# A change to a kernel

A Trainium2 kernel in Tile for eight cores. Each change is traced through the code before it is run; then its result is given, and at the end why.

## The inputs

From the reference program:

~~~python
kernel_name = 'mk_xattn_ffn_d1_seqx_r8_bac557'
~~~

The reference program's inputs, by name, type and shape, before any split over the cores:

~~~text
x: bfloat16 [16, 56, 512]
ctx_4096: bfloat16 [16, 1500, 512]
L0_xattn_Wq: bfloat16 [512, 512]
L0_xattn_bq: bfloat16 [512]
L0_xattn_Wk: bfloat16 [512, 512]
L0_xattn_bk: bfloat16 [512]
L0_ffn_gate_w: bfloat16 [16, 512]
L0_ffn_bias: bfloat16 [16]
L0_ffn_Wg: bfloat16 [16, 256, 512]
L0_ffn_Wu: bfloat16 [16, 256, 512]
L0_ffn_Wd: bfloat16 [16, 512, 256]
L0_ffn_Sg: bfloat16 [256, 512]
L0_ffn_Su: bfloat16 [256, 512]
L0_ffn_Sd: bfloat16 [512, 256]
~~~

## The kernel

This version passes the check below.

~~~python
from concourse import bass, mybir
BF = mybir.dt.bfloat16
F32 = mybir.dt.float32
ACTF = mybir.ActivationFunctionType
ALU = mybir.AluOpType
AX = mybir.AxisListType
ENG = mybir.EngineType
GROUP = [list(range(8))]
SHARD = ("core_a", "core_b", "hbm")
T = 56
NT = 12
FULL = 11
REST = 92
EPS = 1e-5
def input_shard_spec():
    return {
        "x": (SHARD, None, None),
        "ctx_4096": (SHARD, None, None),
        "L0_ffn_Wg": (SHARD, None, None),
        "L0_ffn_Wu": (SHARD, None, None),
        "L0_ffn_Wd": (SHARD, None, None),
    }
def kernel(tc, ins, outs):
    nc = tc.nc
    out = outs[0]
    x, ctx = ins["x"], ins["ctx_4096"]
    Wq, bq, Wk = ins["L0_xattn_Wq"], ins["L0_xattn_bq"], ins["L0_xattn_Wk"]
    gw, gb = ins["L0_ffn_gate_w"], ins["L0_ffn_bias"]
    Wg, Wu, Wd = ins["L0_ffn_Wg"], ins["L0_ffn_Wu"], ins["L0_ffn_Wd"]
    Sg, Su, Sd = ins["L0_ffn_Sg"], ins["L0_ffn_Su"], ins["L0_ffn_Sd"]
    with tc.sbuf_pool(name="sb", bufs=1) as sb, tc.sbuf_pool(name="wk", bufs=3) as wk, \
            tc.psum_pool(name="ptr", bufs=4) as ptr, tc.psum_pool(name="ps", bufs=2) as pS, \
            tc.psum_pool(name="pc", bufs=2) as pC:
        def st(shape, dt, name):
            return sb.tile(shape, dt, name=name)
        def bank(pool, name, dt=F32):
            return pool.tile([128, 512 if dt == F32 else 1024], dt, name=name, tag="t")
        xall = [st([128, 8, 4, T], BF, f"xall{b}") for b in range(2)]
        cwall = [st([128, 8, T], BF, f"cwall{b}") for b in range(2)]
        recv0 = st([128, 8, 4, T], BF, "recv0")
        recv1 = [st([128, 8, 2, T], BF, f"recv1{h}") for h in range(2)]
        gat0 = st([T, 8, 512], BF, "gat0")
        gat1 = [st([T, 8, 256], BF, f"gat1{h}") for h in range(2)]
        nc.scalar.preload_act_table_set("natural_log_exp_and_others")
        epst = st([128, 1], F32, "epst")
        onesb = st([128, 128], BF, "onesb")
        meanb = st([128, 128], BF, "meanb")
        ident = st([128, 128], BF, "ident")
        hot = st([128, 16, 128], BF, "hot")
        bqz = st([128, 512], BF, "bqz")
        diag = [st([128, T], BF, f"diag{b}") for b in range(2)]
        scx = [st([T, 20], F32, f"scx{b}") for b in range(2)]
        nc.vector.memset(onesb[:], 1.0)
        nc.vector.memset(bqz[:], 0.0)
        nc.vector.memset(epst[:], EPS)
        nc.gpsimd.affine_select(out=ident[:], in_=onesb[:], pattern=[[-1, 128]], compare_op=ALU.is_equal, fill=0.0, base=0, channel_multiplier=1)
        nc.vector.memset(meanb[:], 1.0 / 512)
        nc.gpsimd.memset(hot[:], 1.0)
        for b in range(2):
            nc.vector.memset(diag[b][:], 0.0)
            nc.vector.memset(cwall[b][:], 0.0)
            nc.vector.memset(scx[b][:], 1e30)
        nc.gpsimd.affine_select(out=hot[:], in_=hot[:], pattern=[[-1, 16], [0, 128]], compare_op=ALU.is_equal, fill=0.0, base=0, channel_multiplier=1)
        sel = st([128, 2, 128], BF, "sel")
        pid = nc.gpsimd.partition_id()
        nc.gpsimd.tensor_copy(sel[:], hot[:, bass.ds(pid * 2, 2), :])
        xs = st([112, 512], BF, "xs")
        nc.sync.dma_start(out=xs[:], in_=x[:, :, :].rearrange("b t d -> (b t) d"))
        wq = st([128, 4, 512], BF, "wq")
        nc.sync.dma_start(out=wq[:], in_=Wq[:, :].rearrange("(k p) d -> p k d", p=128))
        wkk = st([128, 4, 512], BF, "wkk")
        nc.sync.dma_start(out=wkk[:], in_=Wk[:, :].rearrange("(k p) d -> p k d", p=128))
        cx = []
        for b in range(2):
            c = st([128, NT, 512], BF, f"cx{b}")
            main = ctx[b, 0:FULL * 128, :].rearrange("(p i) d -> p i d", i=FULL)
            r0 = FULL * 128
            for lo, hi in ((0, 3), (3, 5), (5, 7), (7, 9), (9, 11)):
                nc.sync.dma_start(out=c[:, lo + 1:hi + 1, :], in_=main[:, lo:hi, :])
                if lo == 0:
                    nc.sync.dma_start(out=c[0:80, 0, :], in_=ctx[b, r0:r0 + 80, :])
                    nc.sync.dma_start(out=c[80:92, 0, :], in_=ctx[b, r0 + 80:r0 + 92, :])
            cx.append(c)
        nc.scalar.dma_start(out=bqz[0:1, :], in_=bq[:].rearrange("(o d) -> o d", o=1))
        gws = st([16, 512], BF, "gws")
        nc.scalar.dma_start(out=gws[:], in_=gw[:, :])
        gbb = st([T, 16], BF, "gbb")
        nc.scalar.dma_start(out=gbb[:], in_=gb[:].rearrange("(o e) -> o e", o=1).to_broadcast((T, 16)))
        wraw = {}
        for e in range(2):
            for nm, w in (("g", Wg), ("u", Wu)):
                t = st([128, 2, 512], BF, f"w{nm}{e}")
                nc.sync.dma_start(out=t[:], in_=w[e].rearrange("(i p) h -> p i h", p=128))
                wraw[nm, e] = t
        for e in range(2):
            t = st([128, 4, 256], BF, f"wd{e}")
            nc.sync.dma_start(out=t[:], in_=Wd[e].rearrange("(k p) i -> p k i", p=128))
            wraw["d", e] = t
        for nm, w in (("g", Sg), ("u", Su)):
            t = st([128, 2, 512], BF, f"s{nm}")
            nc.sync.dma_start(out=t[:], in_=w[:, :].rearrange("(i p) h -> p i h", p=128))
            wraw[nm, 2] = t
        t = st([128, 4, 256], BF, "sd")
        nc.sync.dma_start(out=t[:], in_=Sd[:, :].rearrange("(k p) i -> p k i", p=128))
        wraw["d", 2] = t
        flip = [0]
        def evac(dst, src, on=None):
            flip[0] ^= 1
            if on == "v" or on is None and flip[0]:
                nc.vector.tensor_copy(dst, src)
            else:
                nc.scalar.copy(dst, src)
        def transposes(dst, srcs, rows=128, on=None):
            ps = bank(ptr, "tr", BF)
            v = ps[:, 0:len(srcs) * rows].rearrange("p (n r) -> p n r", r=rows)
            for i, s in enumerate(srcs):
                nc.tensor.transpose(v[:, i, :], s, ident[0:rows, 0:rows])
            evac(dst, v, on)
        with tc.collective(replica_groups=GROUP, sems=10, shared_outs=[
                xall[0][:], xall[1][:], cwall[0][0:16], cwall[1][0:16], recv0[:], recv1[0][:], recv1[1][:], gat0[:], gat1[0][:], gat1[1][:]]) as cc, \
                tc.manual_schedule(engines={ENG.PE, ENG.Activation, ENG.DVE}):
            sems = list(cc.sems)
            bs = st([112, 6], F32, "bs1")
            mv = st([112, 2], F32, "mv1")
            nc.vector.bn_stats(bs[:], xs[:])
            nc.vector.bn_aggr(mv[:], bs[:])
            rs = st([112, 1], F32, "rs1")
            nc.scalar.activation(rs[:], mv[:, 1:2], ACTF.Ln, bias=epst[0:112])
            nc.scalar.activation(rs[:], rs[:], ACTF.Exp, scale=-0.5)
            xn = st([112, 512], BF, "xn1")
            nc.vector.tensor_scalar(xn[:], xs[:], mv[:, 0:1], rs[:], ALU.subtract, ALU.mult)
            scr = bank(pC, "scr")
            def warm(n):
                for _ in range(n):
                    nc.tensor.matmul(scr[:], onesb[:], onesb[:].unsqueeze(1).to_broadcast((128, 4, 128)), start=True, stop=True)
            warm(5)
            xT = st([128, 4, 112], BF, "xT")
            transposes(xT[:], [xs[:, k * 128:(k + 1) * 128] for k in range(4)], 112, "s")
            warm(3)
            xnT = st([128, 4, 112], BF, "xnT1")
            transposes(xnT[:], [xn[:, k * 128:(k + 1) * 128] for k in range(4)], 112, "v")
            wqT = st([128, 4, 512], BF, "wqT")
            for d in range(4):
                transposes(wqT[:, :, d * 128:(d + 1) * 128], [wq[:, d, k * 128:(k + 1) * 128] for k in range(4)], on="vs"[d % 2])
            cT = [st([128, NT, 4, 128], BF, f"cT{b}") for b in range(2)]
            rows = [REST] + [128] * FULL
            def ctx_tile(b, j, on):
                r = rows[j]
                ps = bank(ptr, "tr", BF)
                v = ps[:, 0:512].rearrange("p (k r) -> p k r", k=4)
                for k in range(4):
                    nc.tensor.transpose(v[:, k, 0:r], cx[b][0:r, j, k * 128:(k + 1) * 128], ident[0:r, 0:r])
                evac(cT[b][:, j, :, 0:r], v[:, :, 0:r], on)
            def project(dst, w, src, bias, scale):
                for h in range(2):
                    P = bank(pC, "pq")
                    for d in (2 * h, 2 * h + 1):
                        o = P[:, (d % 2) * 112:(d % 2 + 1) * 112]
                        for k in range(4):
                            nc.tensor.matmul(o, w[:, k, d * 128:(d + 1) * 128], src[:, k, :], start=(k == 0), stop=(k == 3 and not bias))
                        if bias:
                            nc.tensor.matmul(o, bqz[:, d * 128:(d + 1) * 128], onesb[:, 0:112], start=False, stop=True)
                    v = P[:, 0:224].rearrange("p (k t) -> p k t", k=2)
                    if h == 0:
                        nc.vector.tensor_scalar(dst[:, 0:2], v, scale, None, ALU.mult)
                    else:
                        nc.scalar.activation(dst[:, 2:4], v, ACTF.Copy, scale=scale)
            qT = st([128, 4, 112], BF, "qT")
            project(qT, wqT, xnT, True, 1.0)
            ctx_tile(0, 1, "v")
            ctx_tile(0, 2, "s")
            ctx_tile(0, 3, "v")
            q2 = st([128, 4, 112], BF, "q2")
            project(q2, wkk, qT, False, 512.0 ** -0.5)
            S = {}
            pm = [[st([128, T], BF, f"pm{b}{h}") for h in range(2)] for b in range(2)]
            def score(b, *js):
                for j in js:
                    h = j // 6
                    first = j in (1, 6)
                    if first:
                        S[b, h] = bank(pS, f"S{b}{h}")
                    o = (j % 6) * T
                    for k in range(4):
                        nc.tensor.matmul(S[b, h][0:rows[j], o:o + T], cT[b][:, j, k, 0:rows[j]], q2[:, k, b * T:(b + 1) * T],
                                         start=(first and k == 0), stop=False, skip_group_check=True)
            def tile_max(b, h, lo, hi, dst):
                nc.vector.tensor_reduce(dst[:], S[b, h][:, lo * T:hi * T].rearrange("p (i t) -> p t i", t=T), AX.X, ALU.max)
            def max_first(b):
                tile_max(b, 0, 1, 6, pm[b][0])
                nc.vector.tensor_tensor(pm[b][0][0:REST], pm[b][0][0:REST], S[b, 0][0:REST, 0:T], ALU.max)
            def max_second(b):
                tile_max(b, 1, 0, 4, pm[b][1])
                nc.vector.tensor_tensor(pm[b][0][:], pm[b][0][:], pm[b][1][:], ALU.max)
            def max_third(b):
                tile_max(b, 1, 4, 6, pm[b][1])
                nc.vector.tensor_tensor(pm[b][0][:], pm[b][0][:], pm[b][1][:], ALU.max)
            def row_max(b):
                pt = bank(pC, "pt", BF)
                nc.tensor.transpose(pt[0:T, 0:128], pm[b][0][:], ident[:])
                mx = st([T, 1], F32, f"mx{b}")
                nc.vector.tensor_reduce(mx[:], pt[0:T, 0:128], AX.X, ALU.max)
                nc.vector.tensor_scalar(diag[b][0:T, :], ident[0:T, 0:T], mx[:], -1.0, ALU.mult, ALU.mult)
            at = [st([128, NT, T], BF, f"at{b}") for b in range(2)]
            def exps(b):
                d = diag[b][:].unsqueeze(1)
                S0, S1 = S[b, 0], S[b, 1]
                nc.tensor.matmul(S0[:, T:6 * T], onesb[:], d.to_broadcast((128, 5, T)), start=False, stop=False, skip_group_check=True)
                nc.tensor.matmul(S0[0:REST, 0:T], onesb[:, 0:REST], diag[b][:], start=False, stop=True, skip_group_check=True)
                nc.tensor.matmul(S1[:, 0:6 * T], onesb[:], d.to_broadcast((128, 6, T)), start=False, stop=True, skip_group_check=True)
                nc.scalar.activation(at[b][:, 1:6, :], S0[:, T:6 * T].rearrange("p (i t) -> p i t", t=T), ACTF.Exp)
                nc.scalar.activation(at[b][0:REST, 0, :], S0[0:REST, 0:T], ACTF.Exp)
                return nc.scalar.activation(at[b][:, 6:12, :], S1[:, 0:6 * T].rearrange("p (i t) -> p i t", t=T), ACTF.Exp)
            A = {}
            def attend(b, js):
                if 1 in js:
                    A[b] = bank(pC, f"A{b}")
                for j in js:
                    r = rows[j]
                    for dk in range(5):
                        lhs = cx[b][0:r, j, dk * 128:(dk + 1) * 128] if dk < 4 else onesb[0:r, :]
                        nc.tensor.matmul(A[b][:, dk * T:(dk + 1) * T], lhs, at[b][0:r, j, :], start=(j == 1 and dk == 0), stop=(j == 11 and dk == 4), skip_group_check=True)
            x2T = [st([128, 4, T], F32, f"x2T{b}") for b in range(2)]
            xn2 = [st([128, 4, T], BF, f"xn2{b}") for b in range(2)]
            xlo = [st([128, 4, T], BF, f"xlo{b}") for b in range(2)]
            sq = [st([128, 2, 4, T], BF, f"sq{b}") for b in range(2)]
            def residual(b):
                rc = st([128, T], F32, f"rc{b}")
                nc.vector.reciprocal(rc[:], A[b][:, 4 * T:5 * T])
                tmp = st([128, 4, T], F32, f"tmp{b}")
                nc.vector.tensor_tensor(tmp[:], A[b][:, 0:4 * T].rearrange("p (k t) -> p k t", k=4), rc[:].unsqueeze(1).to_broadcast((128, 4, T)), ALU.mult)
                nc.vector.tensor_tensor(x2T[b][:], tmp[:], xT[:, :, b * T:(b + 1) * T], ALU.add)
                nc.scalar.activation(sq[b][:, 1], x2T[b][:], ACTF.Square)
                nc.vector.tensor_copy(sq[b][:, 0], x2T[b][:])
            st2 = {}
            def norm2_stats(b):
                pst = bank(pC, f"pst{b}")
                for j in range(2):
                    for k in range(4):
                        nc.tensor.matmul(pst[:, j * T:(j + 1) * T], meanb[:], sq[b][:, j, k, :], start=(j == 0 and k == 0), stop=(j == 1 and k == 3), skip_group_check=True)
                st2[b] = pst
            def norm2_out(b, between=None):
                pst = st2[b]
                m2 = st([128, 2, T], F32, f"m2{b}")
                nc.vector.tensor_copy(m2[:], pst[:, 0:2 * T].rearrange("p (j t) -> p j t", j=2))
                mn = m2[:, 0]
                vr = st([128, T], F32, f"vr{b}")
                nc.vector.tensor_tensor(vr[:], mn, mn, ALU.mult)
                nc.vector.tensor_tensor(vr[:], m2[:, 1], vr[:], ALU.subtract)
                nc.vector.tensor_scalar(vr[:], vr[:], 0.0, None, ALU.max)
                nc.scalar.activation(vr[:], vr[:], ACTF.Ln, bias=epst[:])
                nc.scalar.activation(vr[:], vr[:], ACTF.Exp, scale=-0.5)
                xc = st([128, 4, T], F32, f"xc{b}")
                nc.vector.tensor_tensor(xc[:], x2T[b][:], mn.unsqueeze(1).to_broadcast((128, 4, T)), ALU.subtract)
                if between:
                    between()
                rstd = vr[:].unsqueeze(1).to_broadcast((128, 4, T))
                nc.vector.tensor_tensor(xn2[b][:], xc[:], rstd, ALU.mult)
                n = cc.remote_dma_broadcast_einops(xall[b][:], xn2[b][:], remote_sem=sems[b], repeat="R p k t -> S p R k t")
                cc.wait_inc(sems[b], n, acquire=[xall[b][:]])
                nc.vector.tensor_tensor(xc[:], xc[:], rstd, ALU.mult)
                nc.vector.tensor_tensor(xlo[b][:], xc[:], xn2[b][:], ALU.subtract)
            gwT = st([128, 4, 16], BF, "gwT")
            lgs = {}
            def gate_mm(b):
                lg = lgs[b] = bank(pC, f"lg{b}")
                for h, src in enumerate((xn2[b], xlo[b])):
                    for k in range(4):
                        nc.tensor.matmul(lg[0:T, 0:16], src[:, k, :], gwT[:, k, :], start=(h == 0 and k == 0), stop=(h == 1 and k == 3))
            def gate(b):
                lg = lgs[b]
                th = st([T, 16], F32, f"th{b}")
                sc = scx[b]
                if b == 0:
                    nc.scalar.activation(th[:], lg[0:T, 0:16], ACTF.Exp, scale=-1.0)
                    nc.vector.tensor_scalar(th[:], th[:], 1.0, None, ALU.add)
                    nc.vector.reciprocal(th[:], th[:])
                else:
                    nc.scalar.activation(th[:], lg[0:T, 0:16], ACTF.Tanh, scale=0.5)
                    nc.vector.tensor_scalar(th[:], th[:], 0.5, 0.5, ALU.mult, ALU.add)
                nc.vector.tensor_tensor(sc[:, 0:16], th[:], gbb[:], ALU.add)
                m8 = st([T, 8], F32, f"m8{b}")
                nc.vector.max(m8[:], sc[:, 0:16])
                nc.vector.memset(m8[:, 4:8], 1e30)
                rep = st([T, 20], F32, f"rep{b}")
                nc.vector.match_replace(rep[:], m8[:], sc[:], 0.0)
                w = st([T, 16], F32, f"w{b}")
                ws = st([T, 1], F32, f"ws{b}")
                nc.vector.scalar_tensor_tensor(w[:], sc[:, 0:16], 1.0, rep[:, 0:16], ALU.mult, ALU.subtract, accum_out=ws[:])
                nc.vector.tensor_scalar(ws[:], ws[:], 1e-20, None, ALU.add)
                nc.vector.reciprocal(ws[:], ws[:])
                cw = st([T, 16], BF, f"cw{b}")
                nc.vector.tensor_scalar(cw[:], w[:], ws[:], None, ALU.mult)
                return cw
            def send_cw(b, cw):
                ps = bank(pC, "cwt", BF)
                nc.tensor.transpose(ps[0:16, 0:T], cw[:], ident[0:T, 0:T])
                cwT = st([16, T], BF, f"cwT{b}")
                nc.vector.tensor_copy(cwT[:], ps[0:16, 0:T])
                n = cc.remote_dma_broadcast_einops(cwall[b][0:16], cwT[:], remote_sem=sems[2 + b], repeat="R p t -> S p R t")
                cc.wait_inc(sems[2 + b], n, acquire=[cwall[b][0:16]])
            wT = {}
            todo = []
            for e in range(3):
                for nm in ("g", "u"):
                    wT[nm, e] = st([128, 4, 256], BF, f"w{nm}T{e}")
                wT["d", e] = st([128, 2, 512], BF, f"wdT{e}")
            def w_in(on, nm, e, i):
                transposes(wT[nm, e][:, :, i * 128:(i + 1) * 128], [wraw[nm, e][:, i, k * 128:(k + 1) * 128] for k in range(4)], on=on)
            def w_out(on, e, i):
                transposes(wT["d", e][:, i, :].rearrange("p (k r) -> p k r", k=4), [wraw["d", e][:, k, i * 128:(i + 1) * 128] for k in range(4)], on=on)
            for e in range(2):
                for nm in ("g", "u"):
                    for i in range(2):
                        todo.append((w_in, (nm, e, i)))
            for e in range(2):
                for i in range(2):
                    todo.append((w_out, (e, i)))
            for nm in ("g", "u"):
                for i in range(2):
                    todo.append((w_in, (nm, 2, i)))
            for i in range(2):
                todo.append((w_out, (2, i)))
            def fill(n, on):
                for c in range(n):
                    f, a = todo.pop(0)
                    f(on[c % len(on)], *a)
            cwB = {}
            def spread_cw(b):
                for e in range(2):
                    P = bank(pC, "cwp")
                    nc.tensor.matmul(P[:, 0:448], sel[:, e, :], cwall[b][:].rearrange("p r t -> p (r t)"), start=True, stop=True)
                    t = wk.tile([128, 448], BF, name="cwB", tag=f"cwB{e}")
                    nc.scalar.copy(t[:], P[:, 0:448])
                    cwB[b, e] = t
            z = [st([128, 4, 448], BF, f"z{b}") for b in range(2)]
            pend = {}
            def unit_mm(b, e, i):
                G, U = bank(ptr, "G"), bank(pS, "U")
                for P, nm in ((G, "g"), (U, "u")):
                    for k in range(4):
                        nc.tensor.matmul(P[:, 0:448], wT[nm, e][:, k, i * 128:(i + 1) * 128], xall[b][:, :, k, :], start=(k == 0), stop=(k == 3))
                s = wk.tile([128, 448], BF, name="s", tag="s")
                nc.scalar.activation(s[:], G[:, 0:448], ACTF.Silu)
                t = wk.tile([128, 448], BF, name="t", tag="tt", bufs=4)
                nc.vector.tensor_tensor(t[:], U[:, 0:448], s[:], ALU.mult)
                pend[b, e, i] = t
            def unit_cw(b, e, i):
                nc.vector.tensor_tensor(z[b][:, e * 2 + i, :], pend[b, e, i][:], cwB[b, e][:], ALU.mult)
            def down(b, k, dst):
                D = bank(ptr, "D")
                for j in range(4):
                    nc.tensor.matmul(D[:, 0:448], wT["d", j // 2][:, j % 2, k * 128:(k + 1) * 128], z[b][:, j, :], start=(j == 0), stop=(j == 3))
                evac(dst, D[:, 0:448].rearrange("p (r t) -> p r t", t=T))
            zs = [st([128, 2, T], BF, f"zs{b}") for b in range(2)]
            def shared(b):
                P = bank(pC, "sh")
                for j, nm in enumerate(("g", "u")):
                    for i in range(2):
                        o = (j * 2 + i) * T
                        for k in range(4):
                            nc.tensor.matmul(P[:, o:o + T], wT[nm, 2][:, k, i * 128:(i + 1) * 128], xn2[b][:, k, :], start=(j == 0 and i == 0 and k == 0), stop=(j == 1 and i == 1 and k == 3), skip_group_check=True)
                s = st([128, 2 * T], BF, f"shs{b}")
                nc.scalar.activation(s[:], P[:, 0:2 * T], ACTF.Silu)
                nc.vector.tensor_tensor(zs[b][:].rearrange("p i t -> p (i t)"), P[:, 2 * T:4 * T], s[:], ALU.mult)
            fo = [st([T, 512], BF, f"fo{b}") for b in range(2)]
            def finish(b, k0, n, src):
                O = bank(pC, "O")
                for k in range(n):
                    for i in range(2):
                        nc.tensor.matmul(O[:, k * T:(k + 1) * T], wT["d", 2][:, i, (k0 + k) * 128:(k0 + k + 1) * 128], zs[b][:, i, :], start=(k == 0 and i == 0), stop=False, skip_group_check=True)
                for r in range(8):
                    nc.tensor.matmul(O[:, 0:n * T], ident[:], src[:, r].rearrange("p k t -> p (k t)"), start=False, stop=(r == 7), skip_group_check=True)
                f = st([128, n, T], BF, f"f{b}{k0}")
                nc.vector.tensor_tensor(f[:], O[:, 0:n * T].rearrange("p (k t) -> p k t", t=T), x2T[b][:, k0:k0 + n, :], ALU.add)
                return f
            def token_major(b, k0, n, f):
                ps = bank(pC, "ot", BF)
                for k in range(n):
                    nc.tensor.transpose(ps[0:T, k * 128:(k + 1) * 128], f[:, k, :], ident[:])
                nc.vector.tensor_copy(fo[b][:, k0 * 128:(k0 + n) * 128], ps[0:T, 0:n * 128])
            def gather(b, lo, dst, s):
                n = dst.shape[2]
                inc = cc.remote_dma_broadcast_einops(dst[:], fo[b][:, lo:lo + n], remote_sem=s, repeat="R p d -> S p R d")
                cc.wait_inc(s, inc, acquire=[dst[:]])
                nc.sync.dma_start(out=out.rearrange("(r b) t d -> b t r d", b=2)[b][:, :, lo:lo + n], in_=dst[:])
            transposes(gwT[:], [gws[:, k * 128:(k + 1) * 128] for k in range(4)], 16, "s")
            ctx_tile(0, 0, "v")
            ctx_tile(0, 4, "s")
            ctx_tile(0, 5, "v")
            score(0, 1, 2, 3, 0)
            ctx_tile(0, 6, "s")
            ctx_tile(0, 7, "v")
            score(0, 4, 5)
            ctx_tile(0, 8, "v")
            ctx_tile(0, 9, "s")
            max_first(0)
            score(0, 6, 7)
            ctx_tile(0, 10, "v")
            ctx_tile(0, 11, "s")
            score(0, 8, 9)
            max_second(0)
            score(0, 10, 11)
            max_third(0)
            ctx_tile(1, 1, "s")
            ctx_tile(1, 2, "s")
            row_max(0)
            ctx_tile(1, 3, "s")
            exps(0)
            ctx_tile(1, 0, "v")
            ctx_tile(1, 4, "v")
            ctx_tile(1, 5, "v")
            attend(0, (1, 2, 3, 4, 5, 0))
            ctx_tile(1, 6, "v")
            ctx_tile(1, 7, "s")
            attend(0, range(6, 12))
            ctx_tile(1, 8, "v")
            ctx_tile(1, 9, "s")
            residual(0)
            score(1, 1, 2, 3, 0, 4, 5)
            ctx_tile(1, 10, "s")
            ctx_tile(1, 11, "s")
            score(1, 6, 7, 8, 9)
            norm2_stats(0)
            score(1, 10, 11)
            max_first(1)
            fill(2, "s")
            norm2_out(0, (lambda: (max_second(1), max_third(1))))
            row_max(1)
            fill(4, "vs")
            exps(1)
            gate_mm(0)
            fill(2, "v")
            attend(1, (1, 2, 3, 4, 5, 0))
            cw = gate(0)
            fill(2, "s")
            attend(1, range(6, 12))
            send_cw(0, cw)
            fill(2, "s")
            residual(1)
            fill(4, "s")
            norm2_stats(1)
            norm2_out(1)
            nc.scalar.preload_act_table_set("silu_and_others")
            fill(2, "s")
            unit_mm(0, 0, 0)
            spread_cw(0)
            gate_mm(1)
            cw = gate(1)
            unit_cw(0, 0, 0)
            unit_mm(0, 0, 1)
            send_cw(1, cw)
            unit_cw(0, 0, 1)
            unit_mm(0, 1, 0)
            unit_cw(0, 1, 0)
            unit_mm(0, 1, 1)
            unit_cw(0, 1, 1)
            shared(0)
            spread_cw(1)
            part0 = st([128, 4, 8, T], BF, "part0")
            for k in range(4):
                down(0, k, part0[:, k])
            n = cc.remote_dma_broadcast_einops(recv0[:], part0[:], remote_sem=sems[4], rearrange="R p k S t -> S p R k t")
            cc.wait_inc(sems[4], n, acquire=[recv0[:]])
            for e in range(2):
                for i in range(2):
                    unit_mm(1, e, i)
                    unit_cw(1, e, i)
                    if (e, i) == (1, 0):
                        f = finish(0, 0, 4, recv0)
            token_major(0, 0, 4, f)
            gather(0, 0, gat0, sems[7])
            part1 = [st([128, 2, 8, T], BF, f"part1{h}") for h in range(2)]
            for h in range(2):
                for k in range(2):
                    down(1, 2 * h + k, part1[h][:, k])
                n = cc.remote_dma_broadcast_einops(recv1[h][:], part1[h][:], remote_sem=sems[5 + h], rearrange="R p k S t -> S p R k t")
                cc.wait_inc(sems[5 + h], n, acquire=[recv1[h][:]])
            shared(1)
            for h in range(2):
                f = finish(1, 2 * h, 2, recv1[h])
                token_major(1, 2 * h, 2, f)
                gather(1, h * 256, gat1[h], sems[8 + h])
~~~

## The check

Each version is built for the chip and then run in the instruction-level simulator with its race detector on. The run must end, and the outputs must be finite and agree with the reference within bounds. A version can fail by a data race, a semaphore race, a deadlock, NaN or inf, wrong values, a read of memory that it has not written, or a refusal by the build. The simulator fills memory that was never written with NaN and refuses most reads of bytes that still belong to an earlier tile. Tile gives a tile its slot at its first write; tiles of one tag take their slots in the order in which the code first writes them, while other ready work may be reordered; a deadlock over slots is found when the kernel is built.

## Change 1, to the kernel above

~~~diff
--- before.py
+++ after.py
@@ -1,6 +1,7 @@
 from concourse import bass, mybir
 BF = mybir.dt.bfloat16
 F32 = mybir.dt.float32
+I32 = mybir.dt.int32
 ACTF = mybir.ActivationFunctionType
 ALU = mybir.AluOpType
 AX = mybir.AxisListType
@@ -45,16 +46,16 @@
         epst = st([128, 1], F32, "epst")
         onesb = st([128, 128], BF, "onesb")
         meanb = st([128, 128], BF, "meanb")
+        meanf = st([128, 128], F32, "meanf")
         ident = st([128, 128], BF, "ident")
         hot = st([128, 16, 128], BF, "hot")
-        bqz = st([128, 512], BF, "bqz")
         diag = [st([128, T], BF, f"diag{b}") for b in range(2)]
         scx = [st([T, 20], F32, f"scx{b}") for b in range(2)]
         nc.vector.memset(onesb[:], 1.0)
-        nc.vector.memset(bqz[:], 0.0)
         nc.vector.memset(epst[:], EPS)
         nc.gpsimd.affine_select(out=ident[:], in_=onesb[:], pattern=[[-1, 128]], compare_op=ALU.is_equal, fill=0.0, base=0, channel_multiplier=1)
         nc.vector.memset(meanb[:], 1.0 / 512)
+        nc.gpsimd.memset(meanf[:], 1.0 / 512)
         nc.gpsimd.memset(hot[:], 1.0)
         for b in range(2):
             nc.vector.memset(diag[b][:], 0.0)
@@ -81,7 +82,8 @@
                     nc.sync.dma_start(out=c[0:80, 0, :], in_=ctx[b, r0:r0 + 80, :])
                     nc.sync.dma_start(out=c[80:92, 0, :], in_=ctx[b, r0 + 80:r0 + 92, :])
             cx.append(c)
-        nc.scalar.dma_start(out=bqz[0:1, :], in_=bq[:].rearrange("(o d) -> o d", o=1))
+        bqT = st([128, 4], BF, "bqT")
+        nc.scalar.dma_start(out=bqT[:], in_=bq[:].rearrange("(k p) -> p k", p=128))
         gws = st([16, 512], BF, "gws")
         nc.scalar.dma_start(out=gws[:], in_=gw[:, :])
         gbb = st([T, 16], BF, "gbb")
@@ -134,9 +136,7 @@
                 for _ in range(n):
                     nc.tensor.matmul(scr[:], onesb[:], onesb[:].unsqueeze(1).to_broadcast((128, 4, 128)), start=True, stop=True)
             warm(5)
-            xT = st([128, 4, 112], BF, "xT")
-            transposes(xT[:], [xs[:, k * 128:(k + 1) * 128] for k in range(4)], 112, "s")
-            warm(3)
+            warm(4)
             xnT = st([128, 4, 112], BF, "xnT1")
             transposes(xnT[:], [xn[:, k * 128:(k + 1) * 128] for k in range(4)], 112, "v")
             wqT = st([128, 4, 512], BF, "wqT")
@@ -151,27 +151,28 @@
                 for k in range(4):
                     nc.tensor.transpose(v[:, k, 0:r], cx[b][0:r, j, k * 128:(k + 1) * 128], ident[0:r, 0:r])
                 evac(cT[b][:, j, :, 0:r], v[:, :, 0:r], on)
-            def project(dst, w, src, bias, scale):
+            def project(dst, w, src, scale=None):
                 for h in range(2):
                     P = bank(pC, "pq")
                     for d in (2 * h, 2 * h + 1):
                         o = P[:, (d % 2) * 112:(d % 2 + 1) * 112]
                         for k in range(4):
-                            nc.tensor.matmul(o, w[:, k, d * 128:(d + 1) * 128], src[:, k, :], start=(k == 0), stop=(k == 3 and not bias))
-                        if bias:
-                            nc.tensor.matmul(o, bqz[:, d * 128:(d + 1) * 128], onesb[:, 0:112], start=False, stop=True)
+                            nc.tensor.matmul(o, w[:, k, d * 128:(d + 1) * 128], src[:, k, :], start=(k == 0), stop=(k == 3))
                     v = P[:, 0:224].rearrange("p (k t) -> p k t", k=2)
-                    if h == 0:
-                        nc.vector.tensor_scalar(dst[:, 0:2], v, scale, None, ALU.mult)
+                    o = dst[:, 2 * h:2 * h + 2]
+                    if scale is None:
+                        nc.vector.tensor_tensor(o, v, bqT[:, 2 * h:2 * h + 2].unsqueeze(2).to_broadcast((128, 2, 112)), ALU.add)
+                    elif h == 0:
+                        nc.vector.tensor_scalar(o, v, scale, None, ALU.mult)
                     else:
-                        nc.scalar.activation(dst[:, 2:4], v, ACTF.Copy, scale=scale)
+                        nc.scalar.activation(o, v, ACTF.Copy, scale=scale)
             qT = st([128, 4, 112], BF, "qT")
-            project(qT, wqT, xnT, True, 1.0)
+            project(qT, wqT, xnT)
             ctx_tile(0, 1, "v")
             ctx_tile(0, 2, "s")
             ctx_tile(0, 3, "v")
             q2 = st([128, 4, 112], BF, "q2")
-            project(q2, wkk, qT, False, 512.0 ** -0.5)
+            project(q2, wkk, qT, 512.0 ** -0.5)
             S = {}
             pm = [[st([128, T], BF, f"pm{b}{h}") for h in range(2)] for b in range(2)]
             def score(b, *js):
@@ -212,54 +213,67 @@
                 nc.scalar.activation(at[b][0:REST, 0, :], S0[0:REST, 0:T], ACTF.Exp)
                 return nc.scalar.activation(at[b][:, 6:12, :], S1[:, 0:6 * T].rearrange("p (i t) -> p i t", t=T), ACTF.Exp)
             A = {}
-            def attend(b, js):
-                if 1 in js:
-                    A[b] = bank(pC, f"A{b}")
-                for j in js:
-                    r = rows[j]
-                    for dk in range(5):
-                        lhs = cx[b][0:r, j, dk * 128:(dk + 1) * 128] if dk < 4 else onesb[0:r, :]
-                        nc.tensor.matmul(A[b][:, dk * T:(dk + 1) * T], lhs, at[b][0:r, j, :], start=(j == 1 and dk == 0), stop=(j == 11 and dk == 4), skip_group_check=True)
+            order = (1, 2, 3, 4, 5, 0, 6, 7, 8, 9, 10, 11)
             x2T = [st([128, 4, T], F32, f"x2T{b}") for b in range(2)]
+            xc = [st([128, 4, T], F32, f"xc{b}") for b in range(2)]
             xn2 = [st([128, 4, T], BF, f"xn2{b}") for b in range(2)]
             xlo = [st([128, 4, T], BF, f"xlo{b}") for b in range(2)]
-            sq = [st([128, 2, 4, T], BF, f"sq{b}") for b in range(2)]
-            def residual(b):
-                rc = st([128, T], F32, f"rc{b}")
-                nc.vector.reciprocal(rc[:], A[b][:, 4 * T:5 * T])
-                tmp = st([128, 4, T], F32, f"tmp{b}")
-                nc.vector.tensor_tensor(tmp[:], A[b][:, 0:4 * T].rearrange("p (k t) -> p k t", k=4), rc[:].unsqueeze(1).to_broadcast((128, 4, T)), ALU.mult)
-                nc.vector.tensor_tensor(x2T[b][:], tmp[:], xT[:, :, b * T:(b + 1) * T], ALU.add)
-                nc.scalar.activation(sq[b][:, 1], x2T[b][:], ACTF.Square)
-                nc.vector.tensor_copy(sq[b][:, 0], x2T[b][:])
-            st2 = {}
-            def norm2_stats(b):
-                pst = bank(pC, f"pst{b}")
-                for j in range(2):
-                    for k in range(4):
-                        nc.tensor.matmul(pst[:, j * T:(j + 1) * T], meanb[:], sq[b][:, j, k, :], start=(j == 0 and k == 0), stop=(j == 1 and k == 3), skip_group_check=True)
-                st2[b] = pst
-            def norm2_out(b, between=None):
-                pst = st2[b]
-                m2 = st([128, 2, T], F32, f"m2{b}")
-                nc.vector.tensor_copy(m2[:], pst[:, 0:2 * T].rearrange("p (j t) -> p j t", j=2))
-                mn = m2[:, 0]
-                vr = st([128, T], F32, f"vr{b}")
-                nc.vector.tensor_tensor(vr[:], mn, mn, ALU.mult)
-                nc.vector.tensor_tensor(vr[:], m2[:, 1], vr[:], ALU.subtract)
-                nc.vector.tensor_scalar(vr[:], vr[:], 0.0, None, ALU.max)
-                nc.scalar.activation(vr[:], vr[:], ACTF.Ln, bias=epst[:])
-                nc.scalar.activation(vr[:], vr[:], ACTF.Exp, scale=-0.5)
-                xc = st([128, 4, T], F32, f"xc{b}")
-                nc.vector.tensor_tensor(xc[:], x2T[b][:], mn.unsqueeze(1).to_broadcast((128, 4, T)), ALU.subtract)
-                if between:
-                    between()
-                rstd = vr[:].unsqueeze(1).to_broadcast((128, 4, T))
-                nc.vector.tensor_tensor(xn2[b][:], xc[:], rstd, ALU.mult)
+            sq = [st([128, 4, T], BF, f"sq{b}") for b in range(2)]
+            rc = [st([128, T], F32, f"rc{b}") for b in range(2)]
+            rstd = {}
+            def row_sums(b):
+                A[b, 0], A[b, 1] = bank(pC, f"A0{b}"), bank(pC, f"A1{b}")
+                for j in order:
+                    nc.tensor.matmul(A[b, 1][:, 2 * T:3 * T], onesb[0:rows[j], :], at[b][0:rows[j], j, :], start=(j == 1), stop=(j == 11), skip_group_check=True)
+            def attend(b, h):
+                for dk in range(2):
+                    for j in order:
+                        c0 = (2 * h + dk) * 128
+                        nc.tensor.matmul(A[b, h][:, dk * T:(dk + 1) * T], cx[b][0:rows[j], j, c0:c0 + 128], at[b][0:rows[j], j, :],
+                                         start=(dk == 0 and j == 1), stop=(dk == 1 and j == 11), skip_group_check=True)
+            def recip(b):
+                nc.vector.reciprocal(rc[b][:], A[b, 1][:, 2 * T:3 * T])
+            def residual(b, h):
+                o = x2T[b][:, 2 * h:2 * h + 2]
+                nc.vector.tensor_tensor(o, A[b, h][:, 0:2 * T].rearrange("p (k t) -> p k t", k=2), rc[b][:].unsqueeze(1).to_broadcast((128, 2, T)), ALU.mult)
+                nc.vector.tensor_tensor(o, o, xT[:, 2 * h:2 * h + 2, b * T:(b + 1) * T], ALU.add)
+            def mean_mm(b):
+                M = A[b, "m"] = bank(pC, f"M{b}")
+                for k in range(4):
+                    nc.tensor.matmul(M[:, 0:T], meanf[:], x2T[b][:, k, :], start=(k == 0), stop=(k == 3))
+            def center(b):
+                for h in range(2):
+                    o = xc[b][:, 2 * h:2 * h + 2]
+                    nc.vector.tensor_tensor(o, x2T[b][:, 2 * h:2 * h + 2], A[b, "m"][:, 0:T].unsqueeze(1).to_broadcast((128, 2, T)), ALU.subtract)
+                    nc.scalar.activation(sq[b][:, 2 * h:2 * h + 2], o, ACTF.Square)
+            def var_mm(b):
+                V = A[b, "v"] = bank(pC, f"V{b}")
+                for k in range(4):
+                    nc.tensor.matmul(V[:, 0:T], meanb[:], sq[b][:, k, :], start=(k == 0), stop=(k == 3))
+            def rstd_act(b):
+                r = st([128, T], F32, f"r{b}")
+                nc.scalar.activation(r[:], A[b, "v"][:, 0:T], ACTF.Ln, bias=epst[:])
+                nc.scalar.activation(r[:], r[:], ACTF.Exp, scale=-0.5)
+                rstd[b] = r[:].unsqueeze(1).to_broadcast((128, 4, T))
+            def rstd_newton(b):
+                v = st([128, T], F32, f"v{b}")
+                nc.vector.tensor_scalar(v[:], A[b, "v"][:, 0:T], EPS, None, ALU.add)
+                y = st([128, T], I32, f"y{b}")
+                h = st([128, T], F32, f"h{b}")
+                nc.vector.tensor_scalar(y[:], v[:].bitcast(I32), -0.5, float(0x5F3759DF), ALU.mult, ALU.add)
+                yf = y[:].bitcast(F32)
+                rstd[b] = yf.unsqueeze(1).to_broadcast((128, 4, T))
+                def step():
+                    nc.vector.tensor_tensor(h[:], yf, yf, ALU.mult)
+                    nc.vector.scalar_tensor_tensor(h[:], h[:], -0.5, v[:], ALU.mult, ALU.mult)
+                    nc.vector.scalar_tensor_tensor(yf, h[:], 1.5, yf, ALU.add, ALU.mult)
+                return step
+            def normed(b):
+                nc.vector.tensor_tensor(xn2[b][:], xc[b][:], rstd[b], ALU.mult)
                 n = cc.remote_dma_broadcast_einops(xall[b][:], xn2[b][:], remote_sem=sems[b], repeat="R p k t -> S p R k t")
                 cc.wait_inc(sems[b], n, acquire=[xall[b][:]])
-                nc.vector.tensor_tensor(xc[:], xc[:], rstd, ALU.mult)
-                nc.vector.tensor_tensor(xlo[b][:], xc[:], xn2[b][:], ALU.subtract)
+                nc.gpsimd.tensor_tensor(xc[b][:], xc[b][:], rstd[b], ALU.mult)
+                nc.gpsimd.tensor_tensor(xlo[b][:], xc[b][:], xn2[b][:], ALU.subtract)
             gwT = st([128, 4, 16], BF, "gwT")
             lgs = {}
             def gate_mm(b):
@@ -271,13 +285,8 @@
                 lg = lgs[b]
                 th = st([T, 16], F32, f"th{b}")
                 sc = scx[b]
-                if b == 0:
-                    nc.scalar.activation(th[:], lg[0:T, 0:16], ACTF.Exp, scale=-1.0)
-                    nc.vector.tensor_scalar(th[:], th[:], 1.0, None, ALU.add)
-                    nc.vector.reciprocal(th[:], th[:])
-                else:
-                    nc.scalar.activation(th[:], lg[0:T, 0:16], ACTF.Tanh, scale=0.5)
-                    nc.vector.tensor_scalar(th[:], th[:], 0.5, 0.5, ALU.mult, ALU.add)
+                nc.scalar.activation(th[:], lg[0:T, 0:16], ACTF.Tanh, scale=0.5)
+                nc.vector.tensor_scalar(th[:], th[:], 0.5, 0.5, ALU.mult, ALU.add)
                 nc.vector.tensor_tensor(sc[:, 0:16], th[:], gbb[:], ALU.add)
                 m8 = st([T, 8], F32, f"m8{b}")
                 nc.vector.max(m8[:], sc[:, 0:16])
@@ -331,24 +340,29 @@
                     P = bank(pC, "cwp")
                     nc.tensor.matmul(P[:, 0:448], sel[:, e, :], cwall[b][:].rearrange("p r t -> p (r t)"), start=True, stop=True)
                     t = wk.tile([128, 448], BF, name="cwB", tag=f"cwB{e}")
-                    nc.scalar.copy(t[:], P[:, 0:448])
+                    nc.scalar.activation(t[:], P[:, 0:448], ACTF.Copy, scale=0.5)
                     cwB[b, e] = t
             z = [st([128, 4, 448], BF, f"z{b}") for b in range(2)]
             pend = {}
             def unit_mm(b, e, i):
-                G, U = bank(ptr, "G"), bank(pS, "U")
+                G, U = bank(ptr, "G"), bank(ptr, "U")
                 for P, nm in ((G, "g"), (U, "u")):
                     for k in range(4):
                         nc.tensor.matmul(P[:, 0:448], wT[nm, e][:, k, i * 128:(i + 1) * 128], xall[b][:, :, k, :], start=(k == 0), stop=(k == 3))
-                s = wk.tile([128, 448], BF, name="s", tag="s")
-                nc.scalar.activation(s[:], G[:, 0:448], ACTF.Silu)
+                s = wk.tile([128, 448], F32, name="s", tag="s")
+                nc.scalar.activation(s[:], G[:, 0:448], ACTF.Tanh, scale=0.5)
+                pend[b, e, i] = (G, U, s)
+            def unit_gu(b, e, i):
+                G, U, s = pend[b, e, i]
                 t = wk.tile([128, 448], BF, name="t", tag="tt", bufs=4)
-                nc.vector.tensor_tensor(t[:], U[:, 0:448], s[:], ALU.mult)
+                a = wk.tile([128, 448], BF, name="a", tag="ta", bufs=2)
+                nc.vector.scalar_tensor_tensor(a[:], s[:], 1.0, G[:, 0:448], ALU.add, ALU.mult)
+                nc.vector.tensor_tensor(t[:], U[:, 0:448], a[:], ALU.mult)
                 pend[b, e, i] = t
             def unit_cw(b, e, i):
                 nc.vector.tensor_tensor(z[b][:, e * 2 + i, :], pend[b, e, i][:], cwB[b, e][:], ALU.mult)
             def down(b, k, dst):
-                D = bank(ptr, "D")
+                D = bank(pS, "D")
                 for j in range(4):
                     nc.tensor.matmul(D[:, 0:448], wT["d", j // 2][:, j % 2, k * 128:(k + 1) * 128], z[b][:, j, :], start=(j == 0), stop=(j == 3))
                 evac(dst, D[:, 0:448].rearrange("p (r t) -> p r t", t=T))
@@ -360,9 +374,11 @@
                         o = (j * 2 + i) * T
                         for k in range(4):
                             nc.tensor.matmul(P[:, o:o + T], wT[nm, 2][:, k, i * 128:(i + 1) * 128], xn2[b][:, k, :], start=(j == 0 and i == 0 and k == 0), stop=(j == 1 and i == 1 and k == 3), skip_group_check=True)
-                s = st([128, 2 * T], BF, f"shs{b}")
-                nc.scalar.activation(s[:], P[:, 0:2 * T], ACTF.Silu)
-                nc.vector.tensor_tensor(zs[b][:].rearrange("p i t -> p (i t)"), P[:, 2 * T:4 * T], s[:], ALU.mult)
+                s = st([128, 2 * T], F32, f"shs{b}")
+                a = st([128, 2 * T], F32, f"sha{b}")
+                nc.scalar.activation(s[:], P[:, 0:2 * T], ACTF.Tanh, scale=0.5)
+                nc.vector.scalar_tensor_tensor(a[:], s[:], 1.0, P[:, 0:2 * T], ALU.add, ALU.mult)
+                nc.vector.scalar_tensor_tensor(zs[b][:].rearrange("p i t -> p (i t)"), P[:, 2 * T:4 * T], 0.5, a[:], ALU.mult, ALU.mult)
             fo = [st([T, 512], BF, f"fo{b}") for b in range(2)]
             def finish(b, k0, n, src):
                 O = bank(pC, "O")
@@ -384,7 +400,6 @@
                 inc = cc.remote_dma_broadcast_einops(dst[:], fo[b][:, lo:lo + n], remote_sem=s, repeat="R p d -> S p R d")
                 cc.wait_inc(s, inc, acquire=[dst[:]])
                 nc.sync.dma_start(out=out.rearrange("(r b) t d -> b t r d", b=2)[b][:, :, lo:lo + n], in_=dst[:])
-            transposes(gwT[:], [gws[:, k * 128:(k + 1) * 128] for k in range(4)], 16, "s")
             ctx_tile(0, 0, "v")
             ctx_tile(0, 4, "s")
             ctx_tile(0, 5, "v")
@@ -402,69 +417,97 @@
             max_second(0)
             score(0, 10, 11)
             max_third(0)
+            xT = st([128, 4, 112], BF, "xT")
+            transposes(xT[:], [xs[:, k * 128:(k + 1) * 128] for k in range(4)], 112, "s")
             ctx_tile(1, 1, "s")
+            row_max(0)
             ctx_tile(1, 2, "s")
-            row_max(0)
-            ctx_tile(1, 3, "s")
+            transposes(gwT[:], [gws[:, k * 128:(k + 1) * 128] for k in range(4)], 16, "s")
             exps(0)
+            ctx_tile(1, 3, "v")
             ctx_tile(1, 0, "v")
-            ctx_tile(1, 4, "v")
-            ctx_tile(1, 5, "v")
-            attend(0, (1, 2, 3, 4, 5, 0))
-            ctx_tile(1, 6, "v")
-            ctx_tile(1, 7, "s")
-            attend(0, range(6, 12))
+            row_sums(0)
+            attend(0, 0)
+            recip(0)
+            attend(0, 1)
+            residual(0, 0)
+            ctx_tile(1, 4, "s")
+            ctx_tile(1, 5, "s")
+            residual(0, 1)
+            score(1, 1, 2, 3, 0)
+            mean_mm(0)
+            center(0)
+            ctx_tile(1, 6, "s")
+            score(1, 4, 5)
+            var_mm(0)
+            rstd_act(0)
+            nc.scalar.preload_act_table_set("exp_and_others")
+            max_first(1)
+            ctx_tile(1, 7, "v")
+            normed(0)
             ctx_tile(1, 8, "v")
-            ctx_tile(1, 9, "s")
-            residual(0)
-            score(1, 1, 2, 3, 0, 4, 5)
-            ctx_tile(1, 10, "s")
+            ctx_tile(1, 9, "v")
+            score(1, 6, 7)
+            ctx_tile(1, 10, "v")
             ctx_tile(1, 11, "s")
-            score(1, 6, 7, 8, 9)
-            norm2_stats(0)
+            score(1, 8, 9)
+            fill(2, "sv")
+            max_second(1)
+            gate_mm(0)
             score(1, 10, 11)
-            max_first(1)
+            max_third(1)
+            fill(2, "sv")
+            row_max(1)
+            unit_mm(0, 0, 0)
+            exps(1)
+            cw = gate(0)
+            unit_gu(0, 0, 0)
+            fill(2, "v")
+            row_sums(1)
+            recip(1)
+            attend(1, 0)
+            send_cw(0, cw)
+            attend(1, 1)
+            residual(1, 0)
+            residual(1, 1)
+            unit_mm(0, 0, 1)
+            unit_gu(0, 0, 1)
+            mean_mm(1)
+            center(1)
+            spread_cw(0)
+            unit_cw(0, 0, 0)
             fill(2, "s")
-            norm2_out(0, (lambda: (max_second(1), max_third(1))))
-            row_max(1)
-            fill(4, "vs")
-            exps(1)
-            gate_mm(0)
-            fill(2, "v")
-            attend(1, (1, 2, 3, 4, 5, 0))
-            cw = gate(0)
-            fill(2, "s")
-            attend(1, range(6, 12))
-            send_cw(0, cw)
-            fill(2, "s")
-            residual(1)
+            var_mm(1)
+            step = rstd_newton(1)
+            step()
+            unit_mm(0, 1, 0)
+            step()
+            unit_cw(0, 0, 1)
+            step()
+            normed(1)
+            unit_gu(0, 1, 0)
             fill(4, "s")
-            norm2_stats(1)
-            norm2_out(1)
-            nc.scalar.preload_act_table_set("silu_and_others")
-            fill(2, "s")
-            unit_mm(0, 0, 0)
-            spread_cw(0)
+            unit_mm(0, 1, 1)
+            unit_cw(0, 1, 0)
+            unit_gu(0, 1, 1)
             gate_mm(1)
             cw = gate(1)
-            unit_cw(0, 0, 0)
-            unit_mm(0, 0, 1)
-            send_cw(1, cw)
-            unit_cw(0, 0, 1)
-            unit_mm(0, 1, 0)
-            unit_cw(0, 1, 0)
-            unit_mm(0, 1, 1)
             unit_cw(0, 1, 1)
-            shared(0)
-            spread_cw(1)
             part0 = st([128, 4, 8, T], BF, "part0")
+            fill(6, "s")
             for k in range(4):
                 down(0, k, part0[:, k])
+                if k == 1:
+                    send_cw(1, cw)
             n = cc.remote_dma_broadcast_einops(recv0[:], part0[:], remote_sem=sems[4], rearrange="R p k S t -> S p R k t")
             cc.wait_inc(sems[4], n, acquire=[recv0[:]])
+            shared(0)
             for e in range(2):
                 for i in range(2):
                     unit_mm(1, e, i)
+                    unit_gu(1, e, i)
+                    if (e, i) == (0, 0):
+                        spread_cw(1)
                     unit_cw(1, e, i)
                     if (e, i) == (1, 0):
                         f = finish(0, 0, 4, recv0)
~~~

### Trace

1. Hunks in order.
 - Adds `I32`, an fp32 `meanf`, and `bqT` [128,4] in place of `bqz`.
 - Moves the `xT` transposes later and makes `warm(3)` `warm(4)`.
 - `project` adds the bias on DVE and drops its bias matmul.
 - `attend` becomes `row_sums` plus `attend(b, h)`, using two pC banks per batch (`A[b,0]`, `A[b,1]`) instead of one.
 - The residual and norm split into `recip`, `residual(b,h)`, `mean_mm`, `center`, `var_mm`, `rstd_act`/`rstd_newton` and `normed`. `xlo` moves to GpSimd.
 - The gate uses Tanh for both batches.
 - `spread_cw` scales by 0.5. `unit_mm` takes G and U from ptr, with a new `unit_gu`. `down` uses pS. `shared` uses Tanh.
 - The main sequence is reordered, including `gwT`, `fill`, `send_cw` and the table preloads.

2. Bias. `bqT` is filled by `bq[:].rearrange("(k p) -> p k", p=128)`, so element [p,k] is bq[128k+p], the row that `project` holds in column block d=k. For h=1 the slice 2:4 matches d=2,3. The DVE add has one PSUM input and one SBUF input, which the Trainium skill allows. The transfer uses 2-byte runs, which is slow but is not shown to be illegal.

3. Accumulation in `A[b,1]`. `row_sums` starts at j=1 and writes columns 112:168. `attend(b,1)` later starts with dk=0, j=1, which clears the bank's bits but not its data, as the Trainium skill's PSUM page states. The sums in 112:168 are complete by then and are not written again. For dk=1, j=1, the bits of 56:112 are clear, so that matmul overwrites and the later ones add. This closes.

4. Weight fills. `todo` holds 8 + 4 + 4 + 2 = 18 items. The new calls take 2, 2, 2, 2, 4 and 6, which is 18. `unit_mm(0,0,0)` follows four items: g0 and u0, both halves. `unit_mm(0,1,0)` follows eight, which brings in g1 and u1. `down(0,...)` follows all eighteen, and `shared(0)` comes after that. No weight is read early.

5. Scales. `unit_gu` forms (tanh(g/2)+1)·g·u, which is twice silu(g)·u, and `cwB` carries 0.5. `shared` multiplies by 0.5 itself. The gate's 0.5·tanh+0.5 is a sigmoid. Tanh is in `exp_and_others`, loaded after batch 0's Ln, and batch 1 takes its root by Newton steps. Those start from `0x5F3759DF` minus half the integer pattern. The fp32 ALU loses only low bits there, and three steps repair that. Values agree.

6. ptr (4) and pS (2). `unit_mm(0,0,0)` takes G and U, read by `unit_gu(0,0,0)` before any further `fill`. `unit_mm(0,1,0)` takes two, read by `unit_gu(0,1,0)` before `fill(4)`. At most two remain held when the next transposes come. In pS, S00 and S01 are last read by `exps(0)` before `score(1, 1, 2, 3, 0)` writes S10, and the D tiles follow `exps(1)`. Both close.

7. pC (2 slots, all with `tag="t"`), first part. `row_max(0)` writes pt, and DVE releases it. `row_sums(0)` writes A[0,1] and `attend(0,0)` writes A[0,0]: two held. No other pC tile is written before `residual(0,0)` and `residual(0,1)`, which precede `mean_mm(0)`. M0 is read by `center(0)` and V0 by `rstd_act(0)`, both before `gate_mm(0)` writes lg0. `row_max(1)` writes pt1 and releases it in its own DVE reduce. lg0 is read by the Tanh in `gate(0)`. Two slots suffice through here.

8. pC, batch 1. The lines are `row_sums(1)`, `recip(1)`, `attend(1, 0)`, `send_cw(0, cw)`, `attend(1, 1)`, `residual(1, 0)`, `residual(1, 1)`. Is a slot free for `ps = bank(pC, "cwt", BF)`?
 - `row_sums(1)` first writes A[1,1], whose later accessors are `recip(1)`, `attend(1,1)` and `residual(1,1)`.
 - `attend(1,0)` first writes A[1,0], whose last reader is `residual(1,0)`.
 - The transpose in `send_cw(0)` then makes a third tile, cwt, with both slots held.

9. Which slot can free first? A[1,1] needs `attend(1,1)`, behind the cwt transpose on PE. A[1,0] needs the multiply of `residual(1,0)` on DVE. The code fixes orders by `tc.manual_schedule(engines={ENG.PE, ENG.Activation, ENG.DVE})`. In DVE order `nc.vector.tensor_copy(cwT[:], ps[0:16, 0:T])` stands before that multiply, and it waits for the cwt transpose. The cycle is: transpose waits for the slot, the slot for `residual(1,0)`, `residual(1,0)` for the copy ahead of it on DVE, and the copy for the transpose.

10. Could a lazy slot break the cycle? Slots are given at first write. All three first writes are on PE in the order A[1,1], A[1,0], cwt, so laziness moves nothing. Could lg0 or pt1 be miscounted? Both are already released, so the count is exactly two held plus one wanted. Only moving `residual(1,0)` ahead of the DVE copy would help, and the manual schedule names DVE. The old sequence had one A bank per batch, so A1 plus cwt fitted in two.

11. Later pC users. M1 is read by `center(1)` before `spread_cw(0)` writes its two cwp banks, each released by an ACT copy. V1, lg1, the second cwt, sh and O each find a slot. No second cycle appears. The GpSimd operands (`xc`, `rstd`, `xn2`, `xlo`) are all in SBUF, so the PSUM ban is not met.

12. Weighing. The arithmetic, fill counts and accumulation flags hold. The one fault is three simultaneous pC tiles at `send_cw(0, cw)` with two slots, the freeing reader being behind the dependent copy on an ordered engine. It does not depend on timing, and it would be met while the kernel is built, before any value is computed. The forecast is a slot deadlock.

Verdict before the run: it deadlocks (chance of passing: 7 in 100).

### Result

The version deadlocked.

~~~text
concourse.bass_interp.DeadlockException: Deadlock detected!
Tile cwt_824 (needed by I-825, InstMatmult from kernel.py::306) is waiting for a slot of tag 't' of pool 'pc' (bufs=2); all of that tag's slots are held by A01_785, A11_786.
If the tiles on a line above must be live at the same time, raise bufs= for their tag or give some of them another tag.
Core 0, ins I-827, InstTensorCopy from kernel.py::308 deadlocked waiting for instruction I-825, InstMatmult from kernel.py::306 to complete in instruction I-827
Core 0, ins I-828, InstRemoteDMABroadcastHostgenTriggerAnt from kernel.py::309 deadlocked waiting for instruction I-827, InstTensorCopy from kernel.py::308 to complete in instruction I-828
Core 0, ins I-829, InstRemoteWaitInc from kernel.py::310 deadlocked waiting for instruction I-828, InstRemoteDMABroadcastHostgenTriggerAnt from kernel.py::309 to complete in instruction I-829
Core 0, ins I-830, InstMatmult from kernel.py::232 deadlocked waiting for instruction I-825, InstMatmult from kernel.py::306 to start in instruction I-830
Core 0, ins I-831, InstMatmult from kernel.py::232 deadlocked waiting for instruction I-830, InstMatmult from kernel.py::232 to start in instruction I-831
Core 0, ins I-832, InstMatmult from kernel.py::232 deadlocked waiting for instruction I-831, InstMatmult from kernel.py::232 to start in instruction I-832
Core 0, ins I-836, InstMatmult from kernel.py::232 deadlocked waiting for inst
~~~

## Trying a fix

Steps 8 and 9 found this fault: cwt_824, first written by I-825, finds A01_785 and A11_786 holding both slots of tag 't' in pool 'pc', and I-827 is the copy ahead of `residual(1, 0)`. Sending after that residual lets A[1,0] go first.

~~~diff
--- before.py
+++ after.py
@@ -467,7 +467,7 @@
             recip(1)
             attend(1, 0)
-            send_cw(0, cw)
             attend(1, 1)
             residual(1, 0)
+            send_cw(0, cw)
             residual(1, 1)
             unit_mm(0, 0, 1)
~~~

The last reader of A[1,0] now stands before the cwt copy on DVE and needs only `attend(1, 0)`, so its slot frees for the transpose. `residual(1, 1)` then frees A[1,1]. The send still precedes `spread_cw(0)`, and no tile or space is added. The remaining risk is a fault hidden by the deadlock, such as a race around the GpSimd work or wrong values from the Newton start or the tanh forms. Chance of passing: 82 in 100.

The patched version passed the check.

The run confirms the cure; the patched version was not run on a chip. It gives up starting the cwt transpose and its broadcast before `attend(1, 1)`. Sending before `row_sums(1)` is another place, untested. "needs only `attend(1, 0)`" is false: the multiply also reads `rc` from `recip(1)`.

## Why change 1 failed

The rule, from the message and Tile's slot handling: a tile needs a free slot of its tag at its first write, so the access that is to free that slot must not itself wait, through data or through a fixed engine order, for that write.

The kernel before the change had one A bank per batch, so the A tile of batch 1 and cwt filled the two slots and neither waited for the other's slot.

On a chip. The build stops while the instructions are being ordered, so no program exists and nothing reaches a chip.

The trace in hindsight. The forecast was right, by the right cause; steps 8 and 9 decided it.

Step 10 is false in "Only moving `residual(1,0)` ahead of the DVE copy would help". That move is what the patched version makes, but by the code a send placed before `row_sums(1)` would also do: cwt's copy would then stand ahead of every A access on DVE and wait for none of them.

The trace named no second fault, and the patched version showed none. It leaves cwp and the second cwt in `pC`, so step 11's finding of no second cycle there is borne out. The fills, accumulation flags and arithmetic also held in that check.

To carry over. When a change makes more tiles of one tag live at once, as by splitting one accumulator into two, list the other tiles of that tag first written between those tiles' first write and last access. Where no slot is free, check whether the access that should free one waits for the new tile's write or stands behind an instruction that does.
